# A change to a kernel

A Trainium2 kernel in raw Bass. Each change is traced through the code before it is run; then its result is given, and at the end why.

## The inputs

The reference program's inputs, by name, type and shape:

~~~text
x: float32 [32, 64, 128]
ctx_1024: float32 [32, 128, 128]
L0_xattn_ln_l_w: float32 [128]
L0_xattn_ln_l_b: float32 [128]
L0_xattn_ln_c_w: float32 [128]
L0_xattn_ln_c_b: float32 [128]
L0_xattn_Wq: float32 [128, 1024]
L0_xattn_Wkv: float32 [128, 2048]
L0_xattn_Wo: float32 [1024, 128]
L0_xattn_bo: float32 [128]
L0_attn_wq: float32 [128, 1024]
L0_attn_wk: float32 [128, 1024]
L0_attn_wv: float32 [128, 1024]
L0_attn_wo: float32 [1024, 128]
L0_attn_proj: float32 [64, 64]
L0_attn_w1: float32 [128, 512]
L0_attn_b1: float32 [512]
L0_attn_w2: float32 [512, 128]
L0_attn_b2: float32 [128]
L0_attn_g1: float32 [128]
L0_attn_beta1: float32 [128]
L0_attn_g2: float32 [128]
L0_attn_beta2: float32 [128]
L0_ffn_gate_w: float32 [8, 128]
L0_ffn_gate_b: float32 [8]
L0_ffn_expert_bias: float32 [8]
L0_ffn_w1: float32 [8, 128, 512]
L0_ffn_b1: float32 [8, 512]
L0_ffn_w2: float32 [8, 512, 128]
L0_ffn_b2: float32 [8, 128]
~~~

## The kernel

This version passes the check below. Parts that the changes do not touch are left out, as marked.

~~~python
import concourse.bass as bass
from concourse import mybir
from contextlib import ExitStack
NB, NL, D = 32, 64, 128
NC = 128
H, DH = 16, 64
INNER = H * DH
FF = 512
NE = 8
P = 128
NG = NB // 2
BG = NB // NG
# ... lines 13 to 19 left out
SCALE = DH ** -0.5
# ... lines 21 to 25 left out
        self.before = dict.fromkeys(self.uses, before) if isinstance(before, int) else before
# ... lines 27 to 38 left out
def perceiver_layer(nc, x, ctx, wts, out, slots):
# ... lines 40 to 46 left out
    x_v = x.rearrange("b n d -> (b n) d").rearrange("(g p) d -> g p d", p=P)
# ... lines 48 to 53 left out
    XB = Banks(2, 1, [("heads", q) for q in range(4)] + [("T", 0), ("T", 1), "out"], 2)
    LF = Banks(3, 2, ["h"] + [("qk", k) for k in range(4)] + [("A", 0), ("v", 0), ("A", 1), ("v", 1)], 2)
    LB = Banks(5, 2, [("heads", q) for q in range(4)] + [("T", 0), ("T", 1), "out"], 2)
    F = Banks(7, 1, ["h", "w1", "w2", "zr", "gate"], 3)
    R = Banks(7, 1, ["rank"], F.after(NG))
    E = Banks(0, 8, [(n, r) for r in range(RING) for n in ("z", "hA", "hB", "y")],
              {**XF.after(NG), **XB.after(NG), **LF.after(NG), **LB.after(NG), **R.after(1)})
    es = ExitStack()
    with es:
        def sb(name, shape, dt=F32):
            return es.enter_context(nc.sbuf_tensor(name, shape, dt))
        def sem(name):
            return es.enter_context(nc.semaphore(name))
# ... lines 67 to 71 left out
        absorbed = attn_weights[:, 0:H * P].rearrange("p (h d) -> p h d", h=H)
        wo_x, wq_phi, wk_phi, wo_l = (
# ... lines 74 to 78 left out
        proj2 = sb("proj2", [P, DH])
# ... lines 80 to 82 left out
        state = sb("state", [P, NB // 2, D])
# ... lines 84 to 91 left out
        v_x = sb("v_x", [P, BG, H, DH + 1])
        o_x = sb("o_x", [P, INNER])
# ... lines 94 to 102 left out
        v_l = sb("v_l", [P, H, DH + 1])
        a_t = sb("a_t", [P, 2, 8, NL])
        o_l = sb("o_l", [P, INNER])
# ... lines 106 to 117 left out
        gate_b1_t = sb("gate_b1_t", [P, NE + NE * 4])
# ... lines 119 to 144 left out
        slot_z = o_l[:, 0:RING * D].rearrange("p (r d) -> p r d", d=D)
# ... lines 146 to 148 left out
        w1_now = o_x[:].rearrange("p (r f) -> p r f", f=FF)
# ... lines 150 to 152 left out
        slot_out = o_l[:, RING * D:2 * RING * D].rearrange("p (r d) -> p r d", d=D)
        st_in = sb("st_in", [P, 1 + BG, 6])
        mv_in = sb("mv_in", [P, 1 + BG, 2])
        var_in = sb("var_in", [P, 1 + BG])
        rstd_in = sb("rstd_in", [P, 1 + BG])
        st_x1 = sb("st_x1", [P, 6])
        mv_x1 = sb("mv_x1", [P, 2])
        var_x1 = sb("var_x1", [P, 2])
        rstd_x1 = sb("rstd_x1", [P, 2])
        st_z = sb("st_z", [P, 6])
        mv_z = sb("mv_z", [P, 2])
        var_z = sb("var_z", [P, 1])
        rstd_z = sb("rstd_z", [P, 1])
        den_l = sb("den_l", [P, 2, 4])
        rden_x, rden_l = sb("rden_x", [P, 2, 4]), sb("rden_l", [P, 2, 4])
        ps = [es.enter_context(nc.psum_tensor(f"bank{n}", [P, 512], F32)) for n in range(8)]
        raw = {n: e_w1[:, 2 * k:2 * k + 2, :].rearrange("p a b -> p (a b)")
               for k, n in enumerate(("Wq", "Wk", "wq", "wk"))}
        raw_t = {n: e_w2[:, 8 * k:8 * k + 8, :] for k, n in enumerate(("Wq", "Wk", "wq", "wk"))}
        wv_raw = probs
        bank_filled = [sem(f"bank_filled{n}") for n in range(8)]
        bank_drained = [sem(f"bank_drained{n}") for n in range(8)]
        ident_zeroed = sem("ident_zeroed")
        causal_half = sem("causal_half")
        consts_ready = sem("consts_ready")
        rows_loaded = sem("rows_loaded")
        raw_loaded = sem("raw_loaded")
        weights_loaded = sem("weights_loaded")
        wv_split, ctx_split, h_split = sem("wv_split"), sem("ctx_split"), sem("h_split")
        t_hi_ready = sem("t_hi_ready")
        table_in = sem("table_in")
        cols_loaded = sem("cols_loaded")
        x_loaded = sem("x_loaded")
        ctx_loaded = sem("ctx_loaded")
        pe_waits_passed, dve_waits_passed = sem("pe_waits_passed"), sem("dve_waits_passed")
        pool_waits_passed = sem("pool_waits_passed")
        in_step, x_step, l_step, h_step = sem("in_step"), sem("x_step"), sem("l_step"), sem("h_step")
        var_in_ready, rstd_in_ready = sem("var_in_ready"), sem("rstd_in_ready")
        var_x1_ready, rstd_x1_ready = sem("var_x1_ready"), sem("rstd_x1_ready")
        var_z_ready, rstd_z_ready = sem("var_z_ready"), sem("rstd_z_ready")
        z_in_ready = sem("z_in_ready")
        h_z_ready = sem("h_z_ready")
        f_z_ready = sem("f_z_ready")
        probs_ready = sem("probs_ready")
        relu_ready, phi_exp_ready = sem("relu_ready"), sem("phi_exp_ready")
        bo_added = sem("bo_added")
        b2_added = sem("b2_added")
        var_r_ready, rstd_r_ready = sem("var_r_ready"), sem("rstd_r_ready")
        z_r_ready = sem("z_r_ready")
        f_step, route_step = sem("f_step"), sem("route_step")
        empty_ready = sem("empty_ready")
        routing_consts = sem("routing_consts")
        slots_emptied = sem("slots_emptied")
        e_w1_loaded, e_w2_loaded = sem("e_w1_loaded"), sem("e_w2_loaded")
        chosen_ready = sem("chosen_ready")
        experts_known, slots_known = sem("experts_known"), sem("slots_known")
        slots_written = sem("slots_written")
        z_loaded = [sem(f"z_loaded{r}") for r in range(RING)]
        rest_loaded = [sem(f"rest_loaded{r}") for r in range(RING)]
        w1_now_ready = sem("w1_now_ready")
        b2_ready = sem("b2_ready")
        tokens_written = [sem(f"tokens_written{r}") for r in range(RING)]
        RAW = ("Wq", "Wk", "wq", "wk")
        NRAW, NWTS, NCOLS, NROWS = 8, 6, 12, 5
        block = es.enter_context(nc.Block())
        def steps(engine, step):
            def pairs(s):
                return [s - lag if 0 <= s - lag < NG else None for lag in range(LAG + 1)] \
                    + [s + 1 if s + 1 < NG else None]
            for s in range(LAG):
                step(*pairs(s))
            with engine.Fori(LAG, NG - 1) as s:
                step(s, s - 1, s - 2, s - 3, s - 4, s + 1)
            for s in range(NG - 1, NG + LAG):
                step(*pairs(s))
        def on(g, work, *args):
            if g is not None:
                work(g, *args)
        def experts_near(engine, i):
            packed = engine.value_load(experts_of[0:1, bass.ds(i, 1)], min_val=0, max_val=NE ** (RING + 2) - 1)
            return lambda r: (packed >> (3 * (r + 1))) & (NE - 1)
        def tile_steps(engine, tiles):
            tiles(0, True, False)
            with engine.Fori(1, NS // RING - 1) as i:
                tiles(i, False, False)
            tiles(NS // RING - 1, False, True)
        @block.sync
        def _(sp):
            sp.dma_start(state[:, 0, :], x_v[0]).then_inc(x_loaded, 16)
            sp.dma_start(ctx_in[:], ctx_v[0]).then_inc(ctx_loaded, 16)
            sp.dma_start(raw["Wq"], wts["Wq"]).then_inc(raw_loaded, 16)
            sp.dma_start(raw["Wk"], wts["Wkv"][:, 0:INNER]).then_inc(raw_loaded, 16)
            sp.dma_start(raw["wq"], wts["wq"]).then_inc(raw_loaded, 16)
            sp.dma_start(raw["wk"], wts["wk"]).then_inc(raw_loaded, 16)
            for half in range(2):
                sp.dma_start(proj2[half * DH:(half + 1) * DH, :], wts["proj"]).then_inc(raw_loaded, 16)
            sp.dma_start(gate_in[:], wts["gate_w"]).then_inc(raw_loaded, 16)
            sp.dma_start(b1_in[:], wts["e_b1"].rearrange("e f -> (e f)").rearrange("(k p) -> k p", p=P))\
              .then_inc(raw_loaded, 16)
            sp.dma_start(wv_raw[:, 0, :], wts["Wkv"][:, INNER:2 * INNER]).then_inc(weights_loaded, 16)
            sp.dma_start(wo_x[:], wts["Wo"].rearrange("(c p) n -> p c n", p=P)).then_inc(weights_loaded, 16)
            sp.dma_start(wv_raw[:, 1, :], wts["wv"]).then_inc(weights_loaded, 16)
            sp.dma_start(wo_l[:], wts["wo"].rearrange("(c p) n -> p c n", p=P)).then_inc(weights_loaded, 16)
            sp.dma_start(w1[:], wts["w1"]).then_inc(weights_loaded, 16)
            sp.dma_start(w2[:], wts["w2"].rearrange("(c p) n -> p c n", p=P)).then_inc(weights_loaded, 16)
            sp.dma_start(state[:, 1:, :], x_v[1:NG].rearrange("g p d -> p g d")).then_inc(x_loaded, 16)
            with sp.Fori(1, NG) as g:
                sp.wait_ge(z_in_ready, g)
                sp.dma_start(ctx_in[:], ctx_v[g]).then_inc(ctx_loaded, 16)
            sp.wait_ge(empty_ready, 3)
            sp.dma_start(slots_v.rearrange("n p c -> p n c"),
                         empty_record[:].unsqueeze(1).to_broadcast([P, NS, REC])).then_inc(slots_emptied, 16)
            for n in range(8):
                sp.wait_ge(bank_filled[n], 2)
            sp.dma_start(e_w2[:], wts["e_w2"].rearrange("e f d -> (e f) d").rearrange("(k p) d -> p k d", p=P))\
              .then_inc(e_w2_loaded, 16)
            sp.dma_start(e_w1[:], wts["e_w1"].rearrange("e d f -> d e f")).then_inc(e_w1_loaded, 16)
            sp.wait_ge(slots_written, 16 * NT)
            for stage in (XB, LB):
                sp.wait_ge(bank_filled[stage.bank("out")], stage.count("out", NG - 1) + 1)
            for r in range(RING):
                sp.dma_start(slot_z[:, r, :], slots_v[r, :, 0:D]).then_inc(z_loaded[r], 16)
                sp.dma_start(slot_rest[:, r, :], slots_v[r, :, D:REC]).then_inc(rest_loaded[r], 16)
            with sp.Fori(1, NS // RING) as i:
                for r in range(RING):
                    bank = E.bank(("z", r))
                    sp.wait_ge(bank_filled[bank], E.count(("z", r), i - 1) + 1)
                    sp.dma_start(slot_z[:, r, :], slots_v[RING * i + r, :, 0:D]).then_inc(z_loaded[r], 16)
                    sp.wait_ge(rest_loaded[r], 16 * i)
                    sp.dma_start(slot_rest[:, RING * i + r, :], slots_v[RING * i + r, :, D:REC])\
                      .then_inc(rest_loaded[r], 16)
            for r in range(RING):
                sp.wait_ge(tokens_written[r], 16 * (NS // RING))
        @block.tensor
        def _(pe):
            mm = nc.tensor.matmul
            pe.wait_ge(consts_ready, 2)
            pe.wait_ge(raw_loaded, 16 * NRAW)
            for n in range(8):
                for m in range(4):
                    c = 4 * (n % 2) + m
                    last = nc.tensor.transpose(ps[n][:, m * P:(m + 1) * P],
                                               raw[RAW[n // 2]][:, c * P:(c + 1) * P], ident[:])
                last.then_inc(bank_filled[n], 1)
            for n in range(8):
                pe.wait_ge(bank_drained[n], 1)
            for n in range(8):
                par = slice((n % 2) * DH, (n % 2 + 1) * DH)
                if n < 4:
                    for m in range(4):
                        c = 4 * (n // 2) + m
                        last = mm(ps[n][:, m * P:(m + 1) * P], raw_t["Wq"][par, c, :],
                                  raw_t["Wk"][par, c, :], start=True, stop=True)
                else:
                    for c in range(8):
                        last = mm(ps[n][:, c * DH:(c + 1) * DH], raw_t[RAW[n // 2]][par, c, :],
                                  proj2[par, :], start=True, stop=True)
                last.then_inc(bank_filled[n], 1)
            pe.wait_ge(bank_drained[7], 2)
            nc.tensor.transpose(ps[7][:, 0:NE], gate_in[:], ident[0:NE, 0:NE])
            nc.tensor.transpose(ps[7][:, NE:NE + 4 * NE], b1_in[:], ident[0:4 * NE, 0:4 * NE])\
              .then_inc(bank_filled[7], 1)
            for n in range(8):
                pe.wait_ge(bank_drained[n], 3 if n == 7 else 2)
            pe.wait_ge(weights_loaded, 16 * NWTS)
            pe.wait_ge(wv_split, 2)
            def waits_alone():
                pe.sem_inc(pe_waits_passed, 1)
            def chunk(stage, name, g, reads=()):
                for bank, count in stage.needs(name, reads, g):
                    pe.wait_ge(bank_drained[bank], count)
                bank = stage.bank(name)
                return ps[bank], bank_filled[bank]
            def in_sbuf(stage, names, g):
                counts = {}
                for name in names:
                    counts[stage.bank(name)] = name
                for bank, name in counts.items():
                    pe.wait_ge(bank_drained[bank], stage.count(name, g) + 1)
            def turn_inputs(stage, name, g, z, ready=None):
                bank, filled = chunk(stage, name, g)
                if ready is not None:
                    pe.wait_ge(ready, g + 1)
                for n, rows in enumerate(z):
                    last = nc.tensor.transpose(bank[:, n * P:(n + 1) * P], rows, ident[:])
                last.then_inc(filled, 1)
            def split_product(bank, left, right):
                (left_hi, left_lo), (right_hi, right_lo) = left, right
# ... lines 341 to 349 stand in the diff
                for m in range(4):
                    last = mm(bank[:, m * P:(m + 1) * P], absorbed[:, 4 * k + m, :], lat_t[:],
                              start=True, stop=True)
                last.then_inc(filled, 1)
            def x_scores(g, b, c):
                bank, filled = chunk(XF, ("S", b, c), g, ["ctx", ("t", 2 * c), ("t", 2 * c + 1)])
                pe.wait_ge(ctx_split, g + 1)
                split_product(bank, [part[:, b * NC:(b + 1) * NC] for part in (ctx_hi, ctx_lo)],
                              [part[:, 8 * c:8 * c + 8, b * NL:(b + 1) * NL] for part in (t_hi, t_lo)])\
                    .then_inc(filled, 1)
            def x_values(g, b, c):
                bank, filled = chunk(XF, ("V", b, c), g)
                split_product(bank, [part[:, b * NC:(b + 1) * NC] for part in (ctx_hi, ctx_lo)],
                              [part[:, 0, c * 512:(c + 1) * 512] for part in (wv_hi, wv_lo)]).then_inc(filled, 1)
            def x_pv(g, q):
                bank, filled = chunk(XB, ("heads", q), g)
                if q == 0:
                    pe.wait_ge(probs_ready, g * (2 * BG) + 2 * BG)
                    in_sbuf(XF, [("V", 0, 0), ("V", 0, 1), ("V", 1, 0), ("V", 1, 1)], g)
                for b in range(BG):
                    for m in range(4):
                        h = 4 * q + m
                        last = mm(bank[b * NL:(b + 1) * NL, m * (DH + 1):(m + 1) * (DH + 1)],
                                  probs[:, b, h * NL:(h + 1) * NL], v_x[:, b, h, :],
                                  start=True, stop=True)
                last.then_inc(filled, 1)
            def turn(g, stage, o, c):
# ... lines 377 to 389 left out
            def l_qk(g, k):
                bank, filled = chunk(LF, ("qk", k), g, ["h"] if k == 0 else [])
                w = wq_phi if k < 2 else wk_phi
# ... lines 393 to 402 left out
            def l_scores(g, par):
                rows = slice(par * DH, (par + 1) * DH)
# ... lines 405 to 412 left out
            def l_av(g, half):
                banks = [chunk(LB, ("heads", 2 * half + n), g) for n in range(2)]
                if half == 0:
                    in_sbuf(LF, [("A", 0), ("A", 1), ("v", 0), ("v", 1)], g)
                waits_alone()
                for b in range(BG):
                    rows = slice(b * NL, (b + 1) * NL)
                    for n, (bank, filled) in enumerate(banks):
                        for m in range(4):
                            h = 4 * (2 * half + n) + m
                            last = mm(bank[rows, m * (DH + 1):(m + 1) * (DH + 1)],
                                      a_t[rows, h % 2, h // 2, :], v_l[rows, h, :],
                                      start=True, stop=True)
                        if b == BG - 1:
                            last.then_inc(filled, 1)
            def f_inputs(g):
                turn_inputs(F, "h", g, [f_z[:]], f_z_ready)
            def f_up(g):
                bank, filled = chunk(F, "w1", g, ["h"])
                for c in range(4):
                    last = mm(bank[:, c * P:(c + 1) * P], w1[:, c * P:(c + 1) * P], f_t[:],
                              start=True, stop=True)
                last.then_inc(filled, 1)
            def f_down(g):
                bank, filled = chunk(F, "w2", g, ["w1"])
                for c in range(4):
                    last = mm(bank[:, 0:D], g_t[:, c, :], w2[:, c, :], start=(c == 0), stop=(c == 3))
                last.then_inc(filled, 1)
            def r_inputs(g):
                turn_inputs(F, "zr", g, [z_r[:]], z_r_ready)
            def r_gate(g):
# ... lines 444 to 456 stand in the diff
                on(lf, l_qk, 1)
                on(lb, l_av, 1)
                on(xf, x_t, 2)
                on(lf, l_qk, 2)
# ... lines 461 to 468 stand in the diff
                on(xf, x_values, 0, 0)
                on(xb, turn, XB, o_x, 0)
                on(lf, l_scores, 0)
                on(lb, out_projection, LB, ot_l, wo_l)
                on(xf, x_values, 0, 1)
                on(xb, turn, XB, o_x, 1)
                on(xf, x_scores, 0, 1)
                on(lf, l_values, 0)
                on(xb, out_projection, XB, ot_x, wo_x)
                on(xf, x_scores, 1, 0)
                on(lf, l_scores, 1)
                on(xf, x_values, 1, 0)
                on(lf, l_values, 1)
                on(f, r_inputs)
                on(xf, x_scores, 1, 1)
                on(xf, x_values, 1, 1)
                on(f, r_gate)
            steps(pe, step)
            pe.wait_ge(chosen_ready, 1)
            bank, filled = chunk(R, "rank", 0)
            flat = chosen[:].rearrange("p t e -> p (t e)")
            mm(bank[:, 0:NT * NE], earlier_row[:], flat, start=True, stop=True)
            mm(bank[:, NT * NE:2 * NT * NE], ones[:], flat, start=True, stop=True).then_inc(filled, 1)
            def e_z(i, r):
                pe.wait_ge(z_loaded[r], 16 * i + 16)
                bank, filled = chunk(E, ("z", r), i)
                nc.tensor.transpose(bank[:, 0:P], slot_z[:, r, :], ident[:]).then_inc(filled, 1)
# ... lines 496 to 530 left out
        def _(act):
            for n, name in enumerate(["ln_l_w", "ln_l_b", "ln_c_w", "ln_c_b", "g1", "beta1", "g2", "beta2"]):
                act.dma_start(cols[:, n:n + 1], wts[name].rearrange("(p a) -> p a", a=1)).then_inc(cols_loaded, 16)
            for c in range(4):
                act.dma_start(cols[:, 8 + c:9 + c], wts["b1"][c * P:(c + 1) * P].rearrange("(p a) -> p a", a=1))\
                   .then_inc(cols_loaded, 16)
            for n in range(0, 8, 2):
                act.wait_ge(bank_filled[n], 1)
                nc.scalar.activation(raw_t[RAW[n // 2]][:, 0:4, :], ps[n][:].rearrange("p (c m) -> p c m", m=P),
                                     ACT.Copy).then_inc(bank_drained[n], 1)
            for n in range(0, 8, 2):
                act.wait_ge(bank_filled[n], 2)
                if n < 4:
                    dst = absorbed[:, 8 * (n // 2):8 * (n // 2) + 8:2, :]
                    src = ps[n][:].rearrange("p (c m) -> p c m", m=P)
                else:
                    dst = (wq_phi if n == 4 else wk_phi)[:].rearrange("p (c h e) -> p c h e", h=2, e=DH)[:, :, 0, :]
                    src = ps[n][:].rearrange("p (c e) -> p c e", e=DH)
                nc.scalar.activation(dst, src, ACT.Copy).then_inc(bank_drained[n], 1)
            act.wait_ge(cols_loaded, 16 * NCOLS)
            def filled(stage, name, g):
                bank = stage.bank(name)
                act.wait_ge(bank_filled[bank], stage.count(name, g) + 1)
                return ps[bank], bank_drained[bank]
            def taken(stage, name, g):
                act.wait_ge(bank_drained[stage.bank(name)], stage.count(name, g) + 1)
            def copy_out(stage, name, g, dst, src=lambda bank: bank[:]):
                bank, drained = filled(stage, name, g)
                nc.scalar.activation(dst, src(bank), ACT.Copy).then_inc(drained, 1)
            def x_context(g):
                bank, drained = filled(XF, "ctx", g)
                for dst in (ctx_t, ctx_hi):
                    last = nc.scalar.activation(dst[:], bank[:, 0:BG * NC], ACT.Identity, scale=cols[:, 2:3],
                                                bias=cols[:, 3:4])
                last.then_inc(drained, 1)
# ... lines 566 to 569 left out
            def by_head(bank):
                return bank[:].rearrange("p (h e) -> p h e", e=DH)
            def x_values(g, b, c):
                copy_out(XF, ("V", b, c), g, v_x[:, b, 8 * c:8 * c + 8, 0:DH], by_head)
            def l_values(g, c):
                copy_out(LF, ("v", c), g, v_l[:, 8 * c:8 * c + 8, 0:DH], by_head)
# ... lines 576 to 598 left out
            def step(xf, xb, lf, lb, f, gi):
                on(xf, x_context)
                on(f, f_gelu)
                for k in range(4):
                    on(xf, x_t, k)
                    on(lf, l_exp, k)
                on(lb, turned, LB, ot_l, 0)
                on(lb, turned, LB, ot_l, 1)
                on(xf, x_exp, 0, 0)
                on(xf, x_values, 0, 0)
                on(xb, turned, XB, ot_x, 0)
                on(xf, x_values, 0, 1)
                on(xb, turned, XB, ot_x, 1)
                on(xf, x_exp, 0, 1)
                on(lf, l_values, 0)
                on(xf, x_exp, 1, 0)
                on(xf, x_values, 1, 0)
                on(lf, l_values, 1)
                on(xf, x_exp, 1, 1)
                on(xf, x_values, 1, 1)
            steps(act, step)
            def e_relu(i, r, expert):
                bank, drained = filled(E, ("hA", r), i)
                for c in range(2):
                    last = nc.scalar.activation(hid_t[:, r % 2, c, :], bank[:, c * P:(c + 1) * P], ACT.Relu,
                                                bias=gate_b1_t[:, bass.ds(expert * 4 + (NE + c), 1)])
                last.then_inc(drained, 1)
            def e_first(i, r, expert):
                bank = E.bank(("z", r))
                act.wait_ge(bank_filled[bank], E.count(("z", r), i) + 1)
                nc.scalar.activation(w1_now[:, r % 2, :], e_w1[:, expert, :], ACT.Copy).then_inc(w1_now_ready, 1)
            def tiles(i, first, last):
                expert = experts_near(act, i)
                if first:
                    e_first(i, 0, expert(0))
                for r in range(RING):
                    if r + 1 < RING:
                        e_first(i, r + 1, expert(r + 1))
                    elif not last:
                        e_first(i + 1, 0, expert(RING))
                    e_relu(i, r, expert(r))
            act.wait_ge(experts_known, 1)
            act.wait_ge(e_w1_loaded, 16)
            tile_steps(act, tiles)
        @block.vector
        def _(dve):
            V = nc.vector
            V.memset(v_x[:, :, :, DH:DH + 1], 1.0)
            V.memset(v_l[:, :, DH:DH + 1], 1.0)
# ... lines 648 to 671 stand in the diff
                def __init__(self, landed, per_pair):
                    self.landed, self.per_pair, self.n = landed, per_pair, 0
                def land(self, g, instruction):
                    self.n += 1
                    instruction.then_inc(self.landed, 1)
                    dve.wait_ge(self.landed, g * self.per_pair + self.n)
                    self.n %= self.per_pair
            of_in, of_x, of_l, of_f = Own(in_step, 2), Own(x_step, 6), Own(l_step, 10), Own(f_step, 3)
            of_h = Own(h_step, 1)
            def filled(stage, name, g):
                bank = stage.bank(name)
                dve.wait_ge(bank_filled[bank], stage.count(name, g) + 1)
                return ps[bank], bank_drained[bank]
            def taken(stage, name, g):
                dve.wait_ge(bank_drained[stage.bank(name)], stage.count(name, g) + 1)
            def var_once(dst, var):
                return V.tensor_scalar(dst, var, EPS, None, ALU.add)
            def var_twice(dst, var):
                return V.tensor_scalar(dst, var, 1.0 + EPS, EPS * EPS, ALU.mult, ALU.add)
            def normalise(dst, src, mv, rstd):
                return V.tensor_scalar(dst, src, mv[:, 0:1], rstd, ALU.subtract, ALU.mult)
            def in_stats(g):
                if isinstance(g, int) and g == 0:
                    dve.wait_ge(x_loaded, 16)
                else:
                    dve.wait_ge(x_loaded, 32)
                dve.wait_ge(ctx_loaded, 16 * g + 16)
                waits_alone()
                V.bn_stats(st_in[:, 0, :], state[:, g, :])
                for b in range(BG):
                    last = V.bn_stats(st_in[:, 1 + b, :], ctx_in[:, b, :])
                of_in.land(g, last)
                waits_alone()
                for n in range(1 + BG):
                    last = V.bn_aggr(mv_in[:, n, :], st_in[:, n, :])
                of_in.land(g, last)
                var_twice(var_in[:, 0:1], mv_in[:, 0:1, 1])
                var_once(var_in[:, 1:], mv_in[:, 1:, 1]).then_inc(var_in_ready, 1)
            def in_normalise(g):
                if not (isinstance(g, int) and g == 0):
                    dve.wait_ge(bank_filled[XF.bank("ctx")], XF.count("ctx", g - 1) + 1)
                dve.wait_ge(rstd_in_ready, g + 1)
                normalise(z_in[:, 0, :], state[:, g, :], mv_in[:, 0, :], rstd_in[:, 0:1])
                for b in range(BG):
                    last = normalise(z_in[:, 1 + b, :], ctx_in[:, b, :], mv_in[:, 1 + b, :],
                                     rstd_in[:, 1 + b:2 + b])
                last.then_inc(z_in_ready, 1)
            def affine_out(g, stage, name, dst, col):
                bank, drained = filled(stage, name, g)
                V.tensor_scalar(dst[:], bank[:, 0:P], cols[:, col:col + 1], cols[:, col + 1:col + 2],
                                ALU.mult, ALU.add).then_inc(drained, 1)
            def x_context_low(g):
                taken(XF, "ctx", g)
                V.tensor_tensor(ctx_lo[:], ctx_t[:], ctx_hi[:].bitcast(F32), ALU.subtract).then_inc(ctx_split, 1)
            def x_t_low(g, k):
                bank, drained = filled(XF, ("t", k), g)
# ... lines 728 to 734 left out
            def l_phi(g, k):
# ... lines 736 to 751 left out
            def divide_heads(g, stage, q, dst, own, eps=None):
                bank, drained = filled(stage, ("heads", q), g)
                heads = bank[:, 0:4 * (DH + 1)].rearrange("p (h e) -> p h e", e=DH + 1)
                r = (rden_l if eps else rden_x)[:, q % 2, :]
                if eps:
                    d = den_l[:, q % 2, :]
                    own.land(g, V.tensor_scalar(d, heads[:, :, DH], eps, None, ALU.add))
                    own.land(g, V.reciprocal(r, d))
                else:
                    own.land(g, V.reciprocal(r, heads[:, :, DH]))
                V.tensor_tensor(dst[:, q * 256:(q + 1) * 256].rearrange("p (h e) -> p h e", e=DH),
                                heads[:, :, 0:DH], r.unsqueeze(2).to_broadcast([P, 4, DH]),
                                ALU.mult).then_inc(drained, 1)
            def row_stats(g, src, st, mv, own):
                waits_alone()
                own.land(g, V.bn_stats(st[:], src))
                waits_alone()
                own.land(g, V.bn_aggr(mv[:], st[:]))
            def l_finish(g):
                bank, drained = filled(LB, "out", g)
                V.tensor_tensor(zf[:], bank[:, 0:D], records[:, g, 0:D], ALU.add).then_inc(drained, 1)
                taken(LB, "out", g)
                row_stats(g, zf[:], st_z, mv_z, of_l)
# ... lines 775 to 778 left out
            def x_finish(g):
                bank, drained = filled(XB, "out", g)
                dve.wait_ge(bo_added, g + 1)
                V.tensor_tensor(state[:, g, :], bank[:, 0:D], x_plus_bo[:], ALU.add).then_inc(drained, 1)
                taken(XB, "out", g)
                row_stats(g, state[:, g, :], st_x1, mv_x1, of_x)
                var_once(var_x1[:, 0:1], mv_x1[:, 1:2])
                var_twice(var_x1[:, 1:2], mv_x1[:, 1:2]).then_inc(var_x1_ready, 1)
            def x_normalise(g):
                dve.wait_ge(rstd_x1_ready, g + 1)
                normalise(records[:, g, 0:D], state[:, g, :], mv_x1, rstd_x1[:, 0:1])
                normalise(h_z[:], state[:, g, :], mv_x1, rstd_x1[:, 1:2]).then_inc(h_z_ready, 1)
            def f_finish(g):
                bank, drained = filled(F, "w2", g)
                dve.wait_ge(b2_added, g + 1)
                V.tensor_tensor(f_sum[:], bank[:, 0:D], zf_b2[:], ALU.add).then_inc(drained, 1)
                taken(F, "w2", g)
                of_f.land(g, V.tensor_tensor(records[:, g, D:2 * D], state[:, g, :], f_sum[:], ALU.add))
                row_stats(g, records[:, g, D:2 * D], st_r, mv_r, of_f)
                var_once(var_r[:], mv_r[:, 1:2]).then_inc(var_r_ready, 1)
            def r_normalise(g):
                dve.wait_ge(rstd_r_ready, g + 1)
                normalise(records[:, g, 0:D], records[:, g, D:2 * D], mv_r, rstd_r[:, 0:1])
                normalise(z_r[:], records[:, g, D:2 * D], mv_r, rstd_r[:, 0:1]).then_inc(z_r_ready, 1)
            def r_turned(g):
                bank, drained = filled(F, "zr", g)
                V.tensor_copy(zr_t[:], bank[:, 0:P]).then_inc(drained, 1)
            def r_logits(g):
                bank, drained = filled(F, "gate", g)
                V.tensor_tensor(logits[:, g, :], bank[:, 0:NE], gate_b_row[:], ALU.add).then_inc(drained, 1)
            def step(xf, xb, lf, lb, f, gi):
# ... lines 810 to 835 stand in the diff
                on(gi, in_normalise)
                on(lb, l_finish)
                on(xf, x_clip, 0, 1)
                on(lb, l_normalise)
                on(xb, x_finish)
                on(xf, x_clip, 1, 0)
                on(lf, l_mask, 1)
                on(xb, x_normalise)
                on(f, r_turned)
# ... lines 845 to 851 stand in the diff
            V.tensor_tensor(wv_lo[:], wv_raw[:], wv_hi[:].bitcast(F32), ALU.subtract).then_inc(wv_split, 1)
            steps(dve, step)
            of_route = Own(route_step, 1 << 30)
            def now(instruction):
                of_route.land(0, instruction)
            def by_tile(tile):
                return tile[:].rearrange("p (t e) -> p t e", e=NE)
            def over_tiles(row):
                return row.unsqueeze(1).to_broadcast([P, NT, NE])
            w = [by_tile(t) for t in work]
            taken(F, "gate", NG - 1)
            now(V.tensor_tensor(logits[:], logits[:], over_tiles(expert_bias_row[:]), ALU.add))
            now(V.tensor_reduce(best[:, 0, :], logits[:], AX.X, ALU.max))
            now(V.tensor_tensor(w[0], logits[:], best[:, 0, :].unsqueeze(2).to_broadcast([P, NT, NE]), ALU.is_ge))
            now(V.scalar_tensor_tensor(out=w[1], in0=w[0], scalar=-float(NE), in1=over_tiles(iota_e[:]),
                                       op0=ALU.mult, op1=ALU.add))
            now(V.tensor_reduce(best[:, 1, :], w[1], AX.X, ALU.min))
            V.tensor_tensor(chosen[:], over_tiles(expert_m8[:]), best[:, 1, :].unsqueeze(2).to_broadcast([P, NT, NE]),
                            ALU.is_equal).then_inc(chosen_ready, 1)
            bank, drained = filled(R, "rank", 0)
            totals = bank[:, NT * NE:2 * NT * NE].rearrange("p (t e) -> p t e", e=NE)
            now(V.tensor_copy(w[0], totals))
            a, b, reach = w[0], w[1], 1
            while reach < NT:
                V.tensor_copy(b[:, 0:reach, :], a[:, 0:reach, :])
                now(V.tensor_tensor(b[:, reach:, :], a[:, reach:, :], a[:, 0:NT - reach, :], ALU.add))
                a, b, reach = b, (w[2] if b is w[1] else w[1]), 2 * reach
# ... lines 879 to 909 left out
            def e_relu(i, r, expert):
                bank, drained = filled(E, ("hB", r), i)
                for m in range(2):
                    b1 = gate_b1_t[:, bass.ds(expert * 4 + (NE + 2 + m), 1)]
# ... lines 914 to 945 left out
        def _(pool):
# ... lines 947 to 949 left out
            pool.dma_start(bo_row[:], wts["bo"].partition_broadcast(P)).then_inc(rows_loaded, 16)
            pool.dma_start(b2_row[:], wts["b2"].partition_broadcast(P)).then_inc(rows_loaded, 16)
            pool.dma_start(gate_b_row[:], wts["gate_b"].partition_broadcast(P)).then_inc(rows_loaded, 16)
            pool.dma_start(expert_bias_row[:], wts["expert_bias"].partition_broadcast(P)).then_inc(rows_loaded, 16)
            pool.dma_start(e_b2[:], wts["e_b2"].rearrange("e d -> (e d)").partition_broadcast(P)).then_inc(rows_loaded, 16)
# ... lines 955 to 960 left out
            G.affine_select(out=ident[:], in_=ident[:], compare_op=ALU.not_equal, fill=1.0, base=0,
                            pattern=[[-1, P]], channel_multiplier=1).then_inc(consts_ready, 1)
            G.memset(empty_record[:], 0.0).then_inc(empty_ready, 1)
            pool.wait_ge(empty_ready, 1)
            G.iota(empty_record[:, 2 * D:REC].bitcast(U32), pattern=[[0, 1]], base=NOBODY,
                   channel_multiplier=0).then_inc(empty_ready, 1)
            pool.wait_ge(empty_ready, 2)
            G.iota(records[:, :, 2 * D:REC].bitcast(U32), pattern=[[P, NT], [0, 1]], base=0, channel_multiplier=1)
            for tile, start, stride in ((expert_m8, -NE, 1), (iota_e, 0, 1), (thresholds, 0, P), (tile_no, 0, 1)):
                G.iota(tile[:], pattern=[[stride, tile.shape[1]]], base=start, channel_multiplier=0,
                       allow_small_or_imprecise_dtypes=True)
            G.memset(ones[:], 1.0)
            G.memset(earlier_row[:], 1.0)
            G.memset(earlier_expert[:], 1.0).then_inc(empty_ready, 1)
            pool.wait_ge(empty_ready, 3)
            G.affine_select(out=earlier_row[:], in_=earlier_row[:], compare_op=ALU.is_ge, fill=0.0, base=-1,
                            pattern=[[1, P]], channel_multiplier=-1)
            G.affine_select(out=earlier_expert[:], in_=earlier_expert[:], compare_op=ALU.is_ge, fill=0.0, base=-1,
                            pattern=[[1, NE], [-1, NE]], channel_multiplier=0).then_inc(routing_consts, 1)
            pool.wait_ge(routing_consts, 1)
            pool.wait_ge(consts_ready, 2)
            pool.wait_ge(rows_loaded, 16 * NROWS)
            def power(var, rstd, ready, powered, g, n):
                pool.wait_ge(ready, g + 1)
                G.tensor_tensor(rstd, var, minus_half[:, 0:n], ALU.pow).then_inc(powered, 1)
            def taken(stage, name, g):
                pool.wait_ge(bank_drained[stage.bank(name)], stage.count(name, g) + 1)
            def add_bo(g):
                if isinstance(g, int) and g == 0:
                    pool.wait_ge(x_loaded, 16)
                else:
                    pool.wait_ge(x_loaded, 32)
                    taken(XB, "out", g - 1)
                G.tensor_tensor(x_plus_bo[:], state[:, g, :], bo_row[:], ALU.add).then_inc(bo_added, 1)
            def add_b2(g):
                taken(LB, "out", g)
                G.tensor_tensor(zf_b2[:], zf[:], b2_row[:], ALU.add).then_inc(b2_added, 1)
            def rstd_of_in(g):
                power(var_in[:], rstd_in[:], var_in_ready, rstd_in_ready, g, 1 + BG)
            def rstd_of_r(g):
                power(var_r[:], rstd_r[:], var_r_ready, rstd_r_ready, g, 1)
            def rstd_of_z(g):
                power(var_z[:], rstd_z[:], var_z_ready, rstd_z_ready, g, 1)
            def rstd_of_x1(g):
                power(var_x1[:], rstd_x1[:], var_x1_ready, rstd_x1_ready, g, 2)
            def step(xf, xb, lf, lb, f, gi):
                on(xb, add_bo)
                on(gi, rstd_of_in)
                on(f, rstd_of_r)
                on(lb, rstd_of_z)
                on(lb, add_b2)
                on(xb, rstd_of_x1)
            rstd_of_in(0)
            steps(pool, step)
            pool.wait_ge(slots_emptied, 16)
            pool.wait_ge(slots_known, 1)
            pool.wait_ge(z_r_ready, NG)
            for t in range(NT):
                pool.indirect_dma_start(slots, bass.IndirectOffsetOnAxis(ap=slot_of[:, t:t + 1], axis=0),
                                        records[:, t, :], None).then_inc(slots_written, 16)
            def tiles(i, first, last):
                for r in range(RING):
                    pool.wait_ge(bank_drained[E.bank(("y", r))], E.count(("y", r), i) + 1)
# ... lines 1024 to 1056 left out
~~~

## The check

Each version is built for the chip and then run in the instruction-level simulator with its race detector on. The run must end, and the outputs must be finite and agree with the reference within bounds. A version can fail by a data race, a semaphore race, a deadlock, NaN or inf, wrong values, a read of memory that it has not written, or a refusal by the build. The simulator fills memory that was never written with NaN and refuses most reads of bytes that still belong to an earlier tile.

## Change 1, to the kernel above

~~~diff
--- before.py
+++ after.py
@@ -341,9 +341,10 @@
                 mm(bank[:], left_lo, right_hi, start=True, stop=False)
                 mm(bank[:], left_hi, right_lo, start=False, stop=False)
                 return mm(bank[:], left_hi, right_hi, start=False, stop=True)
-            def x_inputs(g):
+            def x_latents(g):
                 pe.wait_ge(z_in_ready, g + 1)
                 turn_inputs(XF, "lat", g, [z_in[:, 0, :]])
+            def x_context(g):
                 turn_inputs(XF, "ctx", g, [z_in[:, 1 + b, :] for b in range(BG)])
             def x_t(g, k):
                 bank, filled = chunk(XF, ("t", k), g, ["lat"] if k == 0 else [])
@@ -444,13 +445,14 @@
                 bank, filled = chunk(F, "gate", g, ["zr"])
                 mm(bank[:, 0:NE], zr_t[:], gate_b1_t[:, 0:NE], start=True, stop=True).then_inc(filled, 1)
             def step(xf, xb, lf, lb, f, gi):
-                on(xf, x_inputs)
+                on(xf, x_latents)
                 on(f, f_inputs)
                 on(lf, l_inputs)
+                on(lb, l_av, 0)
+                on(f, f_up)
                 on(xb, x_pv, 0)
-                on(f, f_up)
+                on(xf, x_context)
                 on(xf, x_t, 0)
-                on(lb, l_av, 0)
                 on(lf, l_qk, 0)
                 on(xb, x_pv, 1)
                 on(xf, x_t, 1)
@@ -461,8 +463,8 @@
                 on(xb, x_pv, 2)
                 on(f, f_down)
                 on(xf, x_t, 3)
+                on(lf, l_qk, 3)
                 on(xb, x_pv, 3)
-                on(lf, l_qk, 3)
                 on(lb, turn, LB, o_l, 0)
                 on(xf, x_scores, 0, 0)
                 on(lb, turn, LB, o_l, 1)
@@ -648,24 +650,6 @@
             V.memset(per_tile[:], 0.0)
             V.memset(zero[:], 0.0)
             V.memset(minus_half[:], -0.5).then_inc(consts_ready, 1)
-            for n in range(1, 8, 2):
-                dve.wait_ge(bank_filled[n], 1)
-                V.tensor_copy(raw_t[RAW[n // 2]][:, 4:8, :],
-                              ps[n][:].rearrange("p (c m) -> p c m", m=P)).then_inc(bank_drained[n], 1)
-            for n in range(1, 8, 2):
-                dve.wait_ge(bank_filled[n], 2)
-                if n < 4:
-                    dst = absorbed[:, 8 * (n // 2) + 1:8 * (n // 2) + 8:2, :]
-                    src = ps[n][:].rearrange("p (c m) -> p c m", m=P)
-                else:
-                    dst = (wq_phi if n == 5 else wk_phi)[:].rearrange("p (c h e) -> p c h e", h=2, e=DH)[:, :, 1, :]
-                    src = ps[n][:].rearrange("p (c e) -> p c e", e=DH)
-                V.tensor_copy(dst, src).then_inc(bank_drained[n], 1)
-            dve.wait_ge(bank_filled[7], 3)
-            V.tensor_copy(gate_b1_t[:], ps[7][:, 0:5 * NE]).then_inc(bank_drained[7], 1)
-            dve.wait_ge(cols_loaded, 16 * NCOLS)
-            dve.wait_ge(consts_ready, 2)
-            dve.wait_ge(rows_loaded, 16 * NROWS)
             def waits_alone():
                 dve.sem_inc(dve_waits_passed, 1)
             class Own:
@@ -810,26 +794,26 @@
                 on(xf, affine_out, XF, "lat", lat_t, 0)
                 on(f, affine_out, F, "h", f_t, 6)
                 on(lf, affine_out, LF, "h", h_t, 4)
+                on(lb, divide_heads, LB, 0, o_l, of_l, 1e-6)
+                on(lb, divide_heads, LB, 1, o_l, of_l, 1e-6)
                 on(xb, divide_heads, XB, 0, o_x, of_x)
                 on(xf, x_context_low)
                 on(xf, x_t_low, 0)
-                on(lb, divide_heads, LB, 0, o_l, of_l, 1e-6)
-                on(lb, divide_heads, LB, 1, o_l, of_l, 1e-6)
                 on(xb, divide_heads, XB, 1, o_x, of_x)
                 on(lf, l_phi, 0)
                 on(xf, x_t_low, 1)
                 on(gi, in_stats)
+                on(lf, l_phi, 1)
                 on(lb, divide_heads, LB, 2, o_l, of_l, 1e-6)
-                on(lf, l_phi, 1)
                 on(lb, divide_heads, LB, 3, o_l, of_l, 1e-6)
                 on(xf, x_t_low, 2)
                 on(xb, divide_heads, XB, 2, o_x, of_x)
                 on(lf, l_phi, 2)
-                on(f, f_finish)
                 on(xf, x_t_low, 3)
-                on(xb, divide_heads, XB, 3, o_x, of_x)
                 on(lf, l_split)
                 on(lf, l_phi, 3)
+                on(xb, divide_heads, XB, 3, o_x, of_x)
+                on(f, f_finish)
                 on(xf, x_clip, 0, 0)
                 on(f, r_normalise)
                 on(lf, l_mask, 0)
@@ -845,7 +829,25 @@
                 on(xf, x_clip, 1, 1)
                 on(f, r_logits)
             in_stats(0)
+            for n in range(1, 8, 2):
+                dve.wait_ge(bank_filled[n], 1)
+                V.tensor_copy(raw_t[RAW[n // 2]][:, 4:8, :],
+                              ps[n][:].rearrange("p (c m) -> p c m", m=P)).then_inc(bank_drained[n], 1)
             in_normalise(0)
+            for n in range(1, 8, 2):
+                dve.wait_ge(bank_filled[n], 2)
+                if n < 4:
+                    dst = absorbed[:, 8 * (n // 2) + 1:8 * (n // 2) + 8:2, :]
+                    src = ps[n][:].rearrange("p (c m) -> p c m", m=P)
+                else:
+                    dst = (wq_phi if n == 5 else wk_phi)[:].rearrange("p (c h e) -> p c h e", h=2, e=DH)[:, :, 1, :]
+                    src = ps[n][:].rearrange("p (c e) -> p c e", e=DH)
+                V.tensor_copy(dst, src).then_inc(bank_drained[n], 1)
+            dve.wait_ge(bank_filled[7], 3)
+            V.tensor_copy(gate_b1_t[:], ps[7][:, 0:5 * NE]).then_inc(bank_drained[7], 1)
+            dve.wait_ge(cols_loaded, 16 * NCOLS)
+            dve.wait_ge(consts_ready, 2)
+            dve.wait_ge(rows_loaded, 16 * NROWS)
             dve.wait_ge(weights_loaded, 16 * NWTS)
             V.tensor_copy(wv_hi[:], wv_raw[:]).then_inc(wv_split, 1)
             dve.wait_ge(wv_split, 1)
~~~

### Trace

1. Hunks in order.
- PE: `x_inputs` splits into `x_latents` (XF "lat", waits `z_in_ready`) and `x_context` (XF "ctx").
- PE `step`: `l_av` 0 and `f_up` go before `x_pv` 0; `x_context` goes after it (LB banks 5 and 6, F bank 7, XB bank 2, XF).
- PE: `l_qk` 3 goes before `x_pv` 3 (LF, XB).
- DVE: the setup copies and the waits on `cols_loaded`, `consts_ready`, `rows_loaded` leave the top.
- DVE `step`: LB divides 0 and 1 go before XB 0; `l_phi` 1 before LB divide 2; XB divide 3 and `f_finish` move later.
- DVE tail: first copies sit between `in_stats(0)` and `in_normalise(0)`; second copies and waits follow.

2. Does `x_context` read `z_in` unguarded? `pe.wait_ge(z_in_ready, g + 1)` is earlier on PE in the same step, and `on(xf, ...)` guards both halves. One DVE `inc` follows all three normalises. Overwriting for g+1 waits on `bank_filled[XF.bank("ctx")]`, whose transposes follow the "lat" one; the Trainium skill's TensorE page has MATMULs complete in program order. Closed.

3. Can the first-round copies starve? PE fills n=0..7, each count 1, after `consts_ready` 2 and `raw_loaded` 128. DVE's `minus_half` increment precedes the moved code. Apart from its own `in_step` counts, `in_stats(0)` waits only on `x_loaded` and `ctx_loaded`, which SP issues first. Odd banks then drain to 1 on DVE, even ones on ACT, so PE can start round two.

4. Does `in_normalise(0)` block on work behind it? It waits `rstd_in_ready` 1, from Pool's `rstd_of_in(0)`. Pool first needs `consts_ready` 2, `rows_loaded` 80 and `var_in_ready` 1. The increments are issued by Pool itself, by DVE's early memset or by `in_stats(0)`. None follows `in_normalise(0)`. PE round two needs only drained 1, already given. No cycle.

5. Do the copies keep their counts? Odd banks reach 2, bank 7 reaches 3 through `gate_b1_t`. PE waits for 3 on bank 7 and 2 elsewhere. `cols`, row constants and the weight wait still precede `steps(dve, step)`. `in_stats` and `in_normalise` use none of them; `minus_half` is Pool's operand. The `in_step` values are 1 and 2 as in `Own(in_step, 2)`.

6. `x_loaded` is incremented by two ungated SP DMAs, yet `in_stats(0)` waits 16. The DMA page warns that two DMAs sharing a semaphore can fill each other's count. The wait, both increments and their issue order are unaltered; it now only runs earlier. No new pairing arises, but the hazard itself is not closed by a line.

7. PE at a middle step s=6: xf=6, xb=5, lf=4, lb=3, f=2. `l_av(3,0)` waits for LB banks freed by pair 2 and `in_sbuf(LF, ...)` for pair 3, produced in step 5. `f_up(2)` needs F "h" drained, DVE's second item. `x_pv(5,0)` needs probs 24 and the V chunks from step 5. None needs "ctx" of pair 6. ACT starts on `x_context(6)`, which PE reaches without ACT's `f_gelu`. No cycle.

8. DVE: LB 0 and 1 are filled by `l_av(3,0)`, now before `x_pv(5,0)`, matching the divide order. `l_av` 1 follows `l_qk` 1 on PE, so `l_phi` 1 before LB divide 2 also matches. With LF on banks 3 and 4, qk 3 reuses qk 1's bank, whose `l_phi` is earlier. XB has one bank: `x_pv` 3 needs heads 2 divided, still before.

9. Does late `f_finish` hold anything? It reads `zf_b2` of pair 2, added in step 5; Pool's next `add_b2(3)` waits for `l_finish(3)`, which still follows. Pool's `rstd_of_r(2)` precedes `rstd_of_z(3)`, and `f_finish` still precedes `r_normalise` and `l_finish`. Bank 7 is next wanted by `r_inputs`, late on PE.

10. `Own` counts: `of_l` lands 8 in divides plus 2 in `row_stats`, `of_x` 4+2, `of_f` 3; relative order inside each is unchanged. `o_l` is rewritten only after heads of the new pair are filled, behind the prior `turn` on PE. Bodies of `l_phi`, `l_split` and ACT's `l_exp` are left out, so their handshake is unverified; their mutual order is unchanged.

11. Ends: at s=0 only xf and gi run, so "lat", "ctx" and t run without LB. At s=NG+3 = 19 only f runs: `f_up`, `f_down`, `f_finish`, `r_inputs` stay in order.

12. The riskiest new access is PE's later "ctx" transposes of `z_in`, closed by `z_in_ready` before and by the ctx `bank_filled` wait after. No failure was found. A pass is forecast, with the hidden handshakes and step 6 as the remaining doubt.

Verdict before the run: it passes the check (chance of passing: 87 in 100).

### Result

The version failed with a semaphore race.

~~~text
SemaphoreRace: SP (I-68) increments semaphore 128:x_loaded from 16 to 32 and is not ordered after DVE (I-3747)'s wait for it >= 16, which can be met by SP (I-52) (incremented it to 16) and also by this update: on hardware the wait may pass after either.
~~~

## Trying a fix

Step 6 found this: I-52 and I-68 are its two ungated DMAs, counting to 16 and 32, and I-3747 is `in_stats(0)`'s wait, now run early. A repair needs a separate count for pair 0; `add_bo(0)` shares the slip. Raising the wait would delay `in_stats(0)`.

~~~diff
--- before.py
+++ after.py
@@ -184,4 +184,5 @@
         cols_loaded = sem("cols_loaded")
         x_loaded = sem("x_loaded")
+        x_first_loaded = sem("x_first_loaded")
         ctx_loaded = sem("ctx_loaded")
         pe_waits_passed, dve_waits_passed = sem("pe_waits_passed"), sem("dve_waits_passed")
@@ -239,5 +240,5 @@
         @block.sync
         def _(sp):
-            sp.dma_start(state[:, 0, :], x_v[0]).then_inc(x_loaded, 16)
+            sp.dma_start(state[:, 0, :], x_v[0]).then_inc(x_first_loaded, 16)
             sp.dma_start(ctx_in[:], ctx_v[0]).then_inc(ctx_loaded, 16)
             sp.dma_start(raw["Wq"], wts["Wq"]).then_inc(raw_loaded, 16)
@@ -677,7 +678,7 @@
             def in_stats(g):
                 if isinstance(g, int) and g == 0:
+                    dve.wait_ge(x_first_loaded, 16)
+                else:
                     dve.wait_ge(x_loaded, 16)
-                else:
-                    dve.wait_ge(x_loaded, 32)
                 dve.wait_ge(ctx_loaded, 16 * g + 16)
                 waits_alone()
@@ -990,7 +991,7 @@
             def add_bo(g):
                 if isinstance(g, int) and g == 0:
+                    pool.wait_ge(x_first_loaded, 16)
+                else:
                     pool.wait_ge(x_loaded, 16)
-                else:
-                    pool.wait_ge(x_loaded, 32)
                     taken(XB, "out", g - 1)
                 G.tensor_tensor(x_plus_bo[:], state[:, g, :], bo_row[:], ALU.add).then_inc(bo_added, 1)
~~~

Each semaphore now has one increment of 16, and every printed wait asks for all of it, so no uncounted increment can meet a wait. Pair 0 and pairs 1 onward are separate bytes of `state`, each covered by its own count. One more semaphore is taken. A left-out wait for `x_loaded` at 32 would deadlock, though none is likely. The reordered steps were not reached far enough to be proved, so a second fault remains possible. Chance of passing: 84 in 100.

The patched version passed the check.

The run confirms that the counts no longer race and that no printed or left-out wait needed `x_loaded` at 32; the patched version was not run on a chip. The patch cures the fault and gives up one semaphore, no overlap. "`add_bo(0)` shares the slip" is false: Pool's earlier `rstd_of_in(1)` waits for `in_stats(1)`, which had waited for 32. The Pool hunk is still needed to match the new counts.

## Why change 1 failed

The deciding rule is that, unless earlier waits had already made the counted increments certain to have landed, an increment which a wait did not count and which can also meet it must be ordered after that wait, or after the increments that it counted.

Before the change `in_stats(0)` stood behind `dve.wait_ge(bank_filled[n], 1)`, hence behind PE's `raw_loaded`. The Trainium skill's DMA page has an engine's semaphore write land after its earlier writes. Wq should use all 16 engines, as the first load should, so x had landed. Whether the checker credits this, or merely saw both increments done, is not shown. A chip is exposed too, though rarely, by inference, with many DMAs between the loads.

The trace in hindsight. Step 6 went wrong. It found the two ungated increments and the shared-semaphore warning, then wrote "No new pairing arises" and carried the fault as a remaining doubt. It noticed that the wait "now only runs earlier" but did not ask what had preceded it. The change removes `dve.wait_ge(bank_filled[n], 1)` from before `in_stats(0)`, and PE's first fill follows `pe.wait_ge(raw_loaded, 16 * NRAW)`. Listing the waits lost ahead of `dve.wait_ge(x_loaded, 16)` would have shown that no wait now stands between DVE's start and it. Step 3 praised this very freedom, that `in_stats(0)` "waits only on `x_loaded` and `ctx_loaded`", as freedom from deadlock, without seeing the race. Step 12 then called the "ctx" transposes the riskiest new access, when the riskiest was the `state[:, 0, :]` read behind the moved wait. The orders argued in steps 7 and 8 hold, as the patched version, which keeps them, passed.

To carry over. When a wait on a partial count of a semaphore shared by ungated DMAs moves earlier, list the waits that stood before it and check whether they were what made the first DMA certain to have landed.
